# A change to a kernel

A Trainium2 kernel in raw Bass. Each change is traced through the code before it is run; then its result is given, and at the end why.

## The inputs

The reference program's inputs, by name, type and shape:

~~~text
x: float32 [16, 64, 256]
ctx_2048: float32 [16, 64, 256]
L0_xattn_wq: float32 [256, 256]
L0_xattn_bq: float32 [256]
L0_xattn_wkv: float32 [512, 256]
L0_xattn_bkv: float32 [512]
L0_xattn_wp: float32 [256, 256]
L0_xattn_bp: float32 [256]
L0_ffn_gate_weight: float32 [8, 256]
L0_ffn_gate_w: float32 [8, 176, 256]
L0_ffn_up_w: float32 [8, 176, 256]
L0_ffn_down_w: float32 [8, 256, 176]
L0_ffn_sh_gate_w: float32 [352, 256]
L0_ffn_sh_up_w: float32 [352, 256]
L0_ffn_sh_down_w: float32 [256, 352]
L1_xattn_Wq: float32 [256, 2048]
L1_xattn_Wk: float32 [256, 2048]
L1_xattn_Wv: float32 [256, 2048]
L1_xattn_Wo: float32 [2048, 256]
L1_ffn_W: float32 [256, 256]
L1_ffn_b: float32 [256]
L1_ffn_lora_A: float32 [8, 16, 256]
L1_ffn_lora_B: float32 [8, 256, 16]
L1_ffn_gate_w: float32 [8, 256]
L1_ffn_gate_b: float32 [8]
L2_xattn_Wh: float32 [2, 128, 128]
L2_xattn_wg_w: float32 [256, 256]
L2_xattn_wo_w: float32 [256, 256]
L2_xattn_gn_gamma: float32 [256]
L2_xattn_gn_beta: float32 [256]
L2_ffn_Wg: float32 [256, 8]
L2_ffn_W1: float32 [8, 256, 704]
L2_ffn_W3: float32 [8, 256, 704]
L2_ffn_W2: float32 [8, 704, 256]
L3_ffn_W_q: float32 [256, 128]
L3_ffn_keys: float32 [2, 64, 64]
L3_ffn_down_embed: float32 [512, 256]
L3_ffn_up_embed: float32 [512, 256]
L3_ffn_gate_w: float32 [256, 1024]
L3_ffn_up_w: float32 [256, 1024]
L3_ffn_down_w: float32 [1024, 256]
~~~

## The kernel

This version passes the check below. Parts that the changes do not touch are left out, as marked.

~~~python
import itertools
from contextlib import ExitStack, contextmanager
import concourse.bass as bass
import numpy as np
from concourse import mybir
F32 = mybir.dt.float32
I32 = mybir.dt.int32
U32 = mybir.dt.uint32
ALU = mybir.AluOpType
ACT = mybir.ActivationFunctionType
AX = mybir.AxisListType
P = 128
T = 1024
D = 256
KB = D // P
NT = T // P
# ... lines 17 to 23 left out
EXPERTS = 8
TILES = 2 * T // P + EXPERTS - 1
# ... lines 26 to 31 left out
        self.eng, self.sem, self.passed, self.base, self.n = eng, sem, passed, 0, 0
# ... lines 33 to 54 left out
class Core:
    def __init__(self, nc, ctx, dram):
        self.nc, self.ctx, self.dram = nc, ctx, dram
# ... lines 58 to 60 left out
    def sb(self, name, shape, dt=F32):
        return self.ctx.enter_context(self.nc.sbuf_tensor(name, shape, dt))
    def sem(self, name):
        return self.ctx.enter_context(self.nc.semaphore(name))
# ... lines 65 to 79 left out
    def take(self, *dims, dt=F32, rows=P):
        n = int(np.prod(dims))
        assert self.at + n <= self.width, (self.at, n, self.width)
        ap = self.buf[0:rows, self.at:self.at + n]
        self.at += n
        if dt != F32:
            ap = ap.bitcast(dt)
        if len(dims) > 1:
            names = "abcde"[:len(dims)]
            ap = ap.rearrange(f"p ({' '.join(names)}) -> p {' '.join(names)}",
                              **{c: d for c, d in zip(names[1:], dims[1:])})
        return ap
def bc(ap, axis, n):
    shape = list(ap.shape)
    return ap.unsqueeze(axis).broadcast_to(shape[:axis] + [n] + shape[axis:])
# ... lines 95 to 112 left out
    k.zeros = k.sb("zeros", [P, P])
    k.half = k.sb("half", [P, 1])
    k.strip8 = k.sb("strip8", [P, 4])
    k.strip1 = k.sb("strip1", [P, 4])
    k.col8 = k.sb("col8", [P, 4, 32])
    k.strips = k.sb("strips", [P, 2, 4, 4])
    k.strip_ok = k.sem("strip_ok")
    k.bank = k.ctx.enter_context(nc.psum_tensor("bank", [P, 8, 512], F32))
    k.big = k.sb("big", [P, 38200])
# ... lines 122 to 125 left out
    k.moe, k.moe_at = None, None
# ... lines 127 to 139 left out
def constants(k):
    def pool(e):
# ... lines 142 to 150 left out
        e.memset(k.zeros[:, :], 0.0).then_inc(k.const, 1)
# ... lines 152 to 190 left out
def ln_stats_dve(e, k, ch, t, p):
    ch.step_fixed(e.bn_stats(k.st[p][:, :], k.X[:, t, :]))
    ch.step(e.bn_aggr(k.mv[p][:, :], k.st[p][:, :]))
    e.tensor_scalar(k.ve[p][:, :], k.mv[p][:, 1:2], LN_EPS, None, ALU.add).then_inc(k.ln_var, 1)
# ... lines 195 to 211 left out
def ln_tiles_dve(e, k, ch, at0, free=None, then=None):
# ... lines 213 to 230 left out
        ins = e.transpose(k.bank[:, b, kb * P:(kb + 1) * P], k.xs[p][:, kb * P:(kb + 1) * P],
                          k.ident[:, :])
    ins.then_inc(k.xt_ps, 1)
def ln_copy_act(e, k, at, dst, b):
    e.wait_ge(k.xt_ps, at + 1 + CREDIT)
    e.copy(dst, k.bank[:, b, 0:D].rearrange("p (k m) -> p k m", k=KB)).then_inc(k.xt_sb, 1)
def qdq_dve(e, ch, src, dst, s3):
    am, s, rs = s3[:, 0:1], s3[:, 1:2], s3[:, 2:3]
    ch.step(e.tensor_reduce(am, src, AX.X, ALU.max, apply_absolute_value=True))
# ... lines 240 to 245 left out
def mm(e, out, pairs, start=True, stop=True):
    for n, (a, b) in enumerate(pairs):
        ins = e.matmul(out, a, b, start=start and n == 0, stop=stop and n == len(pairs) - 1)
    return ins
def attention_qdq(k, l):
    H, HD = 16, 16
    HP, RG, R = H // 2, 4, 32
    at0 = 8 * l
    done0 = LOADED + 8 * l
    A = Arena(k.arena_buf, 16200)
    W = Arena(k.early, 3472)
# ... lines 257 to 273 left out
    S = {n: k.sem("a0_" + n) for n in per_tile + ("wq_ld", "wk_ld", "wp_ld", "w_dq", "w_ps", "w_sb", "hd", "p_sb",
                                                 "pt_ps", "pt_sb")}
# ... lines 276 to 334 left out
    def dve(e):
        ch = k.chain(e, "dve")
# ... lines 337 to 343 left out
        def maxima(t):
            p = t % 2
            e.wait_ge(S["s_ps"], t + 1)
            s = k.bank[:, SC:SC + RG, 0:4 * SEQ].rearrange("p r (h m) -> p r h m", m=SEQ)
            m = mx[p].rearrange("p (r h) -> p r h", r=RG)
            ch.step(e.tensor_reduce(m, s, AX.X, ALU.max))
            e.tensor_tensor(pr[p], s, bc(m, 3, SEQ), ALU.subtract).then_inc(S["d_sb"], 1)
# ... lines 351 to 358 left out
        def result(t):
            e.wait_ge(S["y_ps"], t + 1)
# ... lines 361 to 371 left out
        e.tensor_tensor(bkm, bc(odd, 1, KB), bc(bqk[:, 2:4], 2, 2), ALU.mult).then_inc(S["hd"], 1)
# ... lines 373 to 390 left out
    def act(e):
        def weights(w, b):
            e.wait_ge(S["w_ps"], w + 1)
            e.copy(wT[w], k.bank[:, b, :].rearrange("p (k m) -> p k m", k=KB)).then_inc(S["w_sb"], 1)
# ... lines 395 to 414 left out
        def exps(t):
            e.wait_ge(S["d_sb"], t + 1)
            for r in (0, 2):
                e.activation(pr[t % 2][:, r:r + 2], pr[t % 2][:, r:r + 2], ACT.Exp, scale=float(HD) ** -0.5)\
                    .then_inc(S["p_sb"], 1)
# ... lines 420 to 424 left out
        def values(t):
            e.wait_ge(S["v_ps"], t + 1)
            e.wait_ge(k.masks, masks0 + 11)
            if t >= 2:
                e.wait_ge(S["o_ps"], t - 1)
            for c in (0, 1):
                ins = e.copy(vbd[t % 2][half(c), :, :, c, 0:HD],
                             k.bank[half(c), V, 0:D].rearrange("p (b h d) -> p b h d", b=2, d=HD))
            ins.then_inc(S["v_cp"], 1)
        def out_rows(t):
            e.wait_ge(S["ot_ps"], t + 1)
            e.copy(oT[t % 2], k.bank[:, TO, 0:D].rearrange("p (k m) -> p k m", k=KB)).then_inc(S["ot_sb"], 1)
# ... lines 437 to 456 left out
    def pe(e):
        bank = k.bank
# ... lines 459 to 485 left out
        def values(t):
            if t >= 3:
                e.wait_ge(k.x_tile, done0 + t - 2)
            if t >= 1:
                e.wait_ge(S["v_cp"], t)
            for b in (0, 1):
                for kb in range(KB):
                    for c in (0, 1):
                        ins = e.matmul(bank[half(c), V, b * P:(b + 1) * P],
                                       k.CTXT[:, kb, t * P + b * SEQ:t * P + (b + 1) * SEQ],
                                       wv[:, kb, c * P:(c + 1) * P], start=kb == 0, stop=kb == KB - 1)
            ins.then_inc(S["v_ps"], 1)
# ... lines 498 to 534 left out
        def result(t):
# ... lines 536 to 539 left out
            mm(e, bank[:, V, D:2 * D], [(oT[t % 2][:, kb], wT[1][:, kb]) for kb in range(KB)]).then_inc(S["y_ps"], 1)
# ... lines 541 to 585 left out
def experts(k, l, F, chunk, row, base, shared_expert, prefix):
    E = EXPERTS
# ... lines 588 to 601 left out
    A = Arena(k.big[:, low:3384], 3384 - low)
# ... lines 603 to 615 left out
    A = Arena(k.big[:, low:3384], 3384 - low)
# ... lines 617 to 619 left out
    if shared_expert:
        A = Arena(k.big[:, 3384:16200], 16200 - 3384)
# ... lines 622 to 624 left out
        FS, FB = 352, (128, 128, 96)
# ... lines 626 to 635 left out
    if k.moe_at is None:
        S = {n: k.sem("m_" + n) for n in MOE_SEMS}
        k.moe, k.moe_at = S, {n: 0 for n in MOE_SEMS}
    S, start = k.moe, dict(k.moe_at)
    ends = dict(gate_ld=16 * (1 + 4 * shared_expert), wts=16 * 2 * E, xn_st=16 * NT, lg_ps=NT, mx=1, ex=1, mk=1, cnt=1,
                hot=2, inv_ps=1, inv_sb=1, inv_t=1, inv=1, eid=1, xgt_ps=TILES, xgt_sb=TILES, gu_ps=TILES, hs=TILES, h_sb=TILES,
                ht_ps=TILES, ht_act=TILES, ht_dve=TILES * (NB > 4), y_ps=TILES, y_sb=TILES, ga0=16 * NT, ga1=16 * NT,
                sh_ps=6, sh_s=6, sh_u=6, sh_h=6, shy_ps=NT, shy=NT)
    ends.update({f"xg{q}": 16 * len(range(q, TILES, RING)) for q in range(RING)})
    ends.update({f"y_st{q}": 16 * len(range(q, TILES, YS)) for q in range(YS)})
    k.moe_at = {n: start[n] + ends[n] for n in MOE_SEMS}
# ... lines 647 to 652 left out
    def after(e, name, n):
        e.wait_ge(S[name], start[name] + n)
    def tell(ins, name, n=1):
# ... lines 656 to 676 left out
    def pool(e):
        for t in range(NT):
            ln_rstd_pool(e, k, at0 + t, t % 2)
        if shared_expert:
            for n in range(6):
                after(e, "sh_u", n + 1)
                both = sh[0:FB[n % 3], n // 3, n % 3]
                tell(e.tensor_tensor(both, both, sg[n % 2][0:FB[n % 3]], ALU.mult), "sh_h")
        after(e, "inv", 1)
        after(e, "xn_st", 16 * NT)
        for s in range(TILES):
            if s >= RING:
                after(e, "xgt_ps", s - RING + 1)
            tell(e.indirect_dma_start(xg[:, s % RING], None, xn_d, bass.IndirectOffsetOnAxis(ap=inv[:, s:s + 1], axis=0)),
# ... lines 691 to 693 left out
        for t in range(NT):
            if t >= 2:
                e.wait_ge(k.x_tile, done0 + t - 1)
            for q in (0, 1):
                tell(e.indirect_dma_start(ya[:, 2 * (t % 2) + q], None, yg_d,
                                          bass.IndirectOffsetOnAxis(ap=idx[:, q, t:t + 1], axis=0)), f"ga{t % 2}", 16)
    def dve(e):
        ch = k.chain(e, "dve")
        for t in (0, 1):
            ln_stats_dve(e, k, ch, t, t)
# ... lines 704 to 706 left out
        for t in range(NT):
# ... lines 708 to 711 left out
            if t + 2 < NT:
                ln_stats_dve(e, k, ch, t + 2, p)
# ... lines 714 to 716 left out
        tell(e.tensor_tensor(LG, lg, bc(mxr, 2, E), ALU.subtract), "mx")
        after(e, "ex", 1)
        ch.step(e.tensor_reduce(smr, EX, AX.X, ALU.add))
        ch.step(e.reciprocal(rir, smr))
        ch.step(e.tensor_tensor(EX, EX, bc(rir, 2, E), ALU.mult))
        if shared_expert:
            ch.step(e.tensor_reduce(GS, EX.rearrange("p t (g e) -> p t g e", g=4), AX.X, ALU.max))
            rank_dve(e, ch, k, GM, GS, 4, ra, rb)
            ch.step(e.tensor_tensor(EX.rearrange("p t (g e) -> p t g e", g=4),
                                    EX.rearrange("p t (g e) -> p t g e", g=4), bc(GM, 3, 2), ALU.mult))
# ... lines 727 to 729 left out
        if not shared_expert:
            ch.step(e.tensor_reduce(smr, W8, AX.X, ALU.add))
            ch.step(e.reciprocal(rir, smr))
            ch.step(e.tensor_tensor(W8, W8, bc(rir, 2, E), ALU.mult))
# ... lines 734 to 736 left out
        for n, d in enumerate((1, 2, 4)):
# ... lines 738 to 741 left out
        for n, d in enumerate((1, 2, 4)):
# ... lines 743 to 747 left out
        ch.step(e.tensor_tensor(PRE, PRE, bc(bx, 1, NT), ALU.add))
# ... lines 749 to 756 left out
        ch.step(e.tensor_tensor(slot, bc(pt, 3, TILES), bc(bc(k.slot_no[:, :], 1, NT), 1, 2), ALU.is_equal))
        ch.step(e.tensor_tensor(slot, slot, bc(bc(k.token_no[:, :], 2, TILES), 1, 2), ALU.mult))
        for q in (0, 1):
            tell(e.tensor_tensor(hot[:, q], bc(pr[:, q], 2, P), bc(k.row_no[:, :], 1, NT), ALU.is_equal), "hot")
        after(e, "inv_ps", 1)
        tell(e.tensor_copy(invT[0:TILES], k.bank[0:TILES, INV, 0:P]), "inv_sb")
        after(e, "inv_t", 1)
        tell(e.tensor_copy(inv, k.bank[:, INV, P:P + TILES]), "inv")
        for d, w in ((pos[:, 0], wA), (pos[:, 1], wB)):
            ch.step(e.tensor_tensor(CN, DM, bc(d, 2, E), ALU.is_equal))
            ch.step(e.tensor_tensor(CN, CN, W8, ALU.mult))
            ch.step(e.tensor_reduce(w, CN, AX.X, ALU.add))
        ch.step(e.tensor_tensor(eq, bc(bend, 1, TILES), bc(k.slot_no[:, :], 2, E), ALU.is_le))
# ... lines 770 to 793 left out
        def result(s):
            after(e, "y_ps", s + 1)
# ... lines 796 to 798 left out
        for s in range(TILES):
# ... lines 800 to 804 left out
        for s in range(TILES - 1 - LAG, TILES):
# ... lines 806 to 812 left out
    def act(e):
        for t in range(NT):
# ... lines 815 to 818 left out
            e.copy(dst, k.bank[:, TURN + t % 2, 0:D].rearrange("p (k m) -> p k m", k=KB)).then_inc(k.xt_sb, 1)
        def shared(n):
# ... lines 821 to 825 left out
            tell(e.copy(sh[0:m, n // 3, n % 3], k.bank[0:m, b + 1, :]), "sh_u")
        after(e, "mx", 1)
        tell(e.activation(EX, LG, ACT.Exp), "ex")
# ... lines 829 to 831 left out
        def rows(s):
# ... lines 833 to 835 left out
            tell(e.copy(xgT[s % 2], k.bank[:, XT[s % 2], 0:D].rearrange("p (k m) -> p k m", k=KB)), "xgt_sb")
# ... lines 837 to 843 left out
        def turned(s):
            after(e, "ht_ps", s + 1)
            if s >= 1 + LAG:
                after(e, "y_ps", s - LAG)
            n = min(NB, 4)
            tell(e.copy(hT[s % 2][0:row, 0:n], k.bank[0:row, HT[s % 2], 0:n * P].rearrange("p (b m) -> p b m", m=P)),
# ... lines 850 to 855 left out
        for s in range(TILES + LAG):
            if s < TILES:
                gate(s)
            if s + 1 < TILES and not LAG:
# ... lines 860 to 862 left out
            if s + 1 < TILES and LAG:
# ... lines 864 to 866 left out
        for s in range(TILES - 1, TILES):
            store(s)
    def pe(e):
        bank = k.bank
# ... lines 871 to 878 left out
        def shared_down(t):
# ... lines 880 to 885 left out
            tell(mm(e, bank[:, SHY[t % 2], 0:D],
                    [(sh[0:n, t // 4, b, t % 4 * P:(t % 4 + 1) * P], shd[0:n, b]) for b, n in enumerate(FB)]), "shy_ps")
# ... lines 888 to 914 left out
        for q in (0, 1):
            after(e, "hot", q + 1)
            for t in range(NT):
                ins = e.matmul(bank[0:TILES, INV, 0:P], slot[:, q, t], hot[:, q, t], start=q == 0 and t == 0,
# ... lines 919 to 921 left out
        tell(e.transpose(bank[:, INV, P:P + TILES], invT[0:TILES], k.ident[0:TILES, 0:TILES]), "inv_t")
# ... lines 923 to 942 left out
        def gate_up(s):
# ... lines 944 to 946 left out
            for c in range(2 * NC):
# ... lines 948 to 951 left out
                if c == 0 and s + 1 < TILES:
# ... lines 953 to 964 left out
        def down(s):
# ... lines 966 to 973 left out
            tell(ins, "y_ps")
        place(0)
        turn(0)
        for s in range(TILES + 1 + LAG):
            if s < TILES:
                gate_up(s)
            if LAG and 1 <= s <= TILES:
# ... lines 981 to 983 left out
            if s + 1 < TILES:
                turn(s + 1)
            if not LAG and s < TILES:
# ... lines 987 to 990 left out
def attention_wide(k, l):
    H, HD = 16, 128
# ... lines 993 to 995 left out
    A = Arena(k.arena_buf, 16200)
# ... lines 997 to 1006 left out
    A = Arena(k.big[:, 8000:16200], 8200)
    kT = [A.take(T) for _ in range(FIRST)]
    v = [A.take(NT, HD) for _ in range(FIRST)]
    S = {n: k.sem("a2_" + n) for n in
         ("w0", "w1", "w2", "w3", "o0", "o1", "f_ps", "f_sb", "s_ps", "d_sb", "p_sb", "pb", "qk_ps", "qk_sb", "v_ps", "v_sb", "pt_ps",
          "pt_act", "pt_dve", "wo_ps", "wo_sb", "c_ps", "c_sb")}
    wsem, osem = [S["w0"], S["w1"], S["w2"], S["w3"]], [S["o0"], S["o1"]]
    g = k.dram
    masks0 = k.count_masks(1)
    QK0, VB, TB, CB, SB_ = 0, 2, 2, 4, 6
# ... lines 1017 to 1042 left out
    def dve(e):
        ch = k.chain(e, "dve")
        e.sem_inc(S["wo_sb"], 2)
        for t in (0, 1):
            ln_stats_dve(e, k, ch, t, t)
        for t in range(NT):
            ln_norm_dve(e, k, at0 + t, t, t % 2).then_inc(k.ln_out, 1)
            if t + 2 < NT:
                ln_stats_dve(e, k, ch, t + 2, t % 2)
# ... lines 1052 to 1058 left out
        def softmax(h):
# ... lines 1060 to 1062 left out
            e.tensor_tensor(s_sb, s, bc(mx, 2, SEQ), ALU.subtract).then_inc(S["d_sb"], 1)
# ... lines 1064 to 1066 left out
            e.tensor_tensor(pb[0:64, :, 0], s_sb[0:64], bc(ri[0:64], 2, SEQ), ALU.mult)
            e.tensor_tensor(pb[64:128, :, 1], s_sb[64:128], bc(ri[64:128], 2, SEQ), ALU.mult).then_inc(S["pb"], 1)
# ... lines 1069 to 1073 left out
        def pT_copy(h):
            e.wait_ge(S["pt_ps"], h + 1)
            e.tensor_copy(pT[:, 4:8], k.bank[:, TB + 1, :].rearrange("p (t m) -> p t m", m=P))\
# ... lines 1077 to 1091 left out
    def act_first(e):
        for h in range(FIRST):
            e.wait_ge(S["f_ps"], 2 * h + 1)
            e.copy(v[h], k.bank[:, first_bank(2 * h):first_bank(2 * h) + 2, :].rearrange("p b (t d) -> p (b t) d", d=HD))\
                .then_inc(S["f_sb"], 1)
            e.wait_ge(S["f_ps"], 2 * h + 2)
            e.copy(kT[h], k.bank[:, first_bank(2 * h + 1):first_bank(2 * h + 1) + 2, :].rearrange("p b n -> p (b n)"))\
                .then_inc(S["f_sb"], 1)
    def act(e):
        for t in range(NT):
            ln_copy_act(e, k, at0 + t, k.XNT[:, :, t * P:(t + 1) * P], t % 2)
        def qk_copy(h):
            for n in range(2 if h < FIRST else 4):
# ... lines 1105 to 1107 left out
                else:
                    ins = e.copy(kT[h % FIRST][:, (n - 2) * HALF:(n - 1) * HALF], k.bank[:, QK0 + n % 2, :])
# ... lines 1110 to 1113 left out
        def rest(h):
            e.wait_ge(S["pt_ps"], h + 1)
            e.copy(pT[:, 0:4], k.bank[:, TB, :].rearrange("p (t m) -> p t m", m=P)).then_inc(S["pt_act"], 1)
            e.wait_ge(S["c_ps"], h + 1)
            e.copy(cT, k.bank[:, CB:CB + 2, :].rearrange("p b n -> p (b n)")).then_inc(S["c_sb"], 1)
# ... lines 1119 to 1127 left out
    def values(e, h, b):
        for t in range(NT):
            ins = mm(e, k.bank[:, b + t // 4, (t % 4) * HD:(t % 4 + 1) * HD],
                     [(k.CTXT[:, kb, t * P:(t + 1) * P], w3[h % FIRST][:, 2, kb]) for kb in range(KB)])
        return ins
    def pe_first(e):
        for h in range(FIRST):
            e.wait_ge(wsem[h], 16)
            for n in (2 * h, 2 * h + 1):
# ... lines 1137 to 1139 left out
                if n % 2 == 0:
                    ins = values(e, h, b)
# ... lines 1142 to 1146 left out
    def pe(e):
        bank = k.bank
# ... lines 1149 to 1152 left out
        def project(h):
# ... lines 1154 to 1160 left out
            if h >= FIRST:
                values(e, h, VB).then_inc(S["v_ps"], 1)
        def scores(h):
            e.wait_ge(S["qk_sb"], qk_at(h + 1) + 2)
            for t in range(NT):
                for b in (0, 1):
                    c = slice((2 * t + b) * SEQ, (2 * t + b + 1) * SEQ)
# ... lines 1168 to 1170 left out
        def turn_p(h):
            e.wait_ge(S["pb"], h + 1)
            for t in range(NT):
                ins = e.transpose(bank[:, TB + t // 4, (t % 4) * P:(t % 4 + 1) * P],
# ... lines 1175 to 1214 left out
        self.sem, self.names = sem, names
# ... lines 1216 to 1223 left out
def lora_mixture(k, l):
    E, R = EXPERTS, 16
    at0, done0 = 8 * l, LOADED + 8 * l
    A = Arena(k.arena_buf, 16200)
    W = Arena(k.late[:, 2100:4100], 2000)
    ga = W.take(KB, E + E * R)
# ... lines 1230 to 1233 left out
    ex = [A.take(1, E) for _ in (0, 1)]
# ... lines 1235 to 1237 left out
    xa = [A.take(E, R) for _ in (0, 1)]
    xaT = [A.take(P) for _ in (0, 1)]
    tmp = [A.take(D) for _ in (0, 1)]
    ld = k.sem("l3_ld")
# ... lines 1242 to 1244 left out
    g = k.dram
    def sp(e):
        for dst, src in ((ga, g["l3_ga"]), (wt, g["l3_w"]), (lb, g["l3_b"]),
                         (bias, g["l3_bias"].partition_broadcast(P)), (gb, g["l3_gb"].partition_broadcast(P))):
            e.dma_start(dst, src).then_inc(ld, 16)
# ... lines 1250 to 1253 left out
    def dve(e):
        ch = k.chain(e, "dve")
        e.wait_ge(ld, 16 * 5)
        def body(i, ahead):
            for p in (0, 1):
# ... lines 1259 to 1261 left out
                dve_.done(e.tensor_scalar(ex[p][:, 0], lg[p][:, 0], m1[p], None, ALU.subtract))
                rank_dve(e, ch, k, mk[p], lg[p], E, ra, rb)
            for p in (0, 1):
                act_.wait(e, i, p, "exp")
                ch.step(e.tensor_tensor(ex[p], ex[p], mk[p], ALU.mult))
                ch.step(e.tensor_reduce(m1[p], ex[p], AX.X, ALU.add))
                ch.step(e.reciprocal(m1[p], m1[p]))
                ch.step(e.tensor_scalar(ex[p][:, 0], ex[p][:, 0], m1[p], None, ALU.mult))
                dve_.done(e.tensor_tensor(xa[p], k.bank[:, 4 * p + 1, E:E + E * R].rearrange("p (e r) -> p e r", r=R),
                                          bc(ex[p][:, 0], 2, R), ALU.mult))
# ... lines 1272 to 1279 left out
    def act(e):
        for i in tiles(e):
            for p in (0, 1):
                ln_copy_act(e, k, i * 2 + (at0 + p), k.xT[p][:, :, :], 4 * p)
            for p in (0, 1):
                dve_.wait(e, i, p, "shift")
                act_.done(e.activation(ex[p], ex[p], ACT.Exp))
            for p in (0, 1):
                pe_.wait(e, i, p, "turn")
                act_.done(e.copy(xaT[p], k.bank[:, 4 * p + 3, 0:P]))
    def pe(e):
        bank = k.bank
        e.wait_ge(ld, 16 * 5)
        for i in tiles(e):
# ... lines 1294 to 1296 left out
            for p in (0, 1):
                e.wait_ge(k.xt_sb, i * 2 + (at0 + p + 1 + CREDIT))
                pe_.done(mm(e, bank[:, 4 * p + 1, 0:E + E * R], [(k.xT[p][:, kb], ga[:, kb]) for kb in range(KB)]))
# ... lines 1300 to 1307 left out
def retention(k, l):
    H, HD = 2, 128
    at0, done0 = 8 * l, LOADED + 8 * l
    A = Arena(k.arena_buf, 16200)
    W = Arena(k.late[:, 4100:6900], 2800)
# ... lines 1313 to 1324 left out
    ld = k.sem("r4_ld")
# ... lines 1326 to 1335 left out
    SB_ = 3
    g = k.dram
    def sp(e):
        for dst, src in ((wh, g["r4_wh"]), (wg, g["r4_wg"]), (wo, g["r4_wo"]), (dn, g["r4_decay"]),
                         (gam, g["r4_gamma"].partition_broadcast(P)), (bet, g["r4_beta"].partition_broadcast(P))):
            e.dma_start(dst, src).then_inc(ld, 16)
# ... lines 1342 to 1354 left out
    def dve(e):
        ch = k.chain(e, "dve")
        e.wait_ge(ld, 16 * 6)
        def body(i, ahead):
            for p in (0, 1):
                pe_.wait(e, i, p, "qk")
                dve_.done(e.tensor_copy(kd[p], bc(k.bank[:, 4 * p + 2, 0:2 * P]
# ... lines 1362 to 1397 left out
    def act(e):
        for i in tiles(e):
            for p in (0, 1):
                ln_copy_act(e, k, i * 2 + (at0 + p), k.xT[p][:, :, :], 4 * p)
            for p in (0, 1):
                pe_.wait(e, i, p, "qk")
                act_.done(e.copy(qs[p], k.bank[:, 4 * p + 1, 0:2 * P].rearrange("p (h m) -> p h m", h=H)))
        for i in tiles(e):
            for p in (0, 1):
                pe2.wait(e, i, p, "turn")
                act2.done(e.copy(yT[p], k.bank[:, 4 * p + 1, 0:D].rearrange("p (k m) -> p k m", k=KB)))
    def pe(e):
        bank = k.bank
        e.wait_ge(ld, 16 * 6)
        S = bank[:, SB_, 0:H * SEQ]
        e.matmul(S, k.zeros[:, 0:P], k.zeros[:, 0:H * SEQ], start=True, stop=False)
# ... lines 1414 to 1439 left out
        e.matmul(S, k.zeros[:, 0:P], k.zeros[:, 0:H * SEQ], start=False, stop=True).then_inc(one, 1)
# ... lines 1441 to 1460 left out
        for i in range(NT // 2 - 1):
            project(i)
            outs(i + 1)
        project(NT // 2 - 1)
    return dict(sp=sp, pool=pool, dve=dve, act=act, pe=pe)
def decay_masks(heads, n):
    gam = np.float32(1.0) - np.float32(2.0) ** (np.float32(-5.0) - np.arange(heads, dtype=np.float32))
    idx = np.arange(n, dtype=np.float32)
    expo = idx[None, :] - idx[:, None]
    d = np.where(expo[None] <= 0, gam[:, None, None].astype(np.float64) ** expo[None], 0.0)
    d = d / np.sqrt(d.sum(axis=-1))[:, None, :]
    return d.astype(np.float32).transpose(2, 0, 1)
def feature_attention(k, l):
    G = 8
    J = 4
    R = 32
    RG = P // R
# ... lines 1478 to 1484 stand in the diff
    A_, B_ = 0, 1
# ... lines 1486 to 1493 stand in the diff
    nT = [A.take(D) for _ in (0, 1)]
    cv = [A.take(KB, GT, R) for _ in (0, 1)]
    pt = [B.take(RG, 2, D) for _ in (0, 1)]
    vs, od = A.take(2 * D), A.take(2 * D)
# ... lines 1498 to 1503 stand in the diff
        return u // UNITS, u % UNITS // 2, u % 2
    def strips(pair):
# ... lines 1506 to 1524 stand in the diff
            if t >= 2:
                after(e, "v_ps", UNITS * (t - 1))
            for kb in range(KB):
                src = k.CTXT[:, kb, t * P:(t + 1) * P].rearrange("p (h j c) -> p h j c", j=2, c=G)
                for j in (0, 1):
                    ins = e.tensor_copy(places(t % 2)[:, kb * G:(kb + 1) * G, j, 2 * G * j:2 * G * j + G], src[:, :, j])
# ... lines 1531 to 1537 stand in the diff
        ln_rstd_pool(e, k, at0 + 1, 1)
        for p in (0, 1):
# ... lines 1540 to 1554 stand in the diff
            if t >= 2:
                after(e, "s_ps", STEPS * UNITS * (t - 1))
                after(e, "xm", t - 1)
            ln_norm_dve(e, k, at0 + t, t, t % 2).then_inc(k.ln_out, 1)
        def top(u, r):
            t, b, jp = halves(u)
            step = STEPS * u + r
# ... lines 1562 to 1568 stand in the diff
            after(e, "od", t + 1)
            ch.step(e.reciprocal(rec, od[:, D:2 * D]))
            e.tensor_tensor(tmp, od[:, 0:D], rec, ALU.mult).then_inc(S["v_sb"], 1)
        def final(t):
            after(e, "v_sb", t + 1)
            e.tensor_tensor(k.X[:, t, :], k.X[:, t, :], tmp, ALU.add).then_inc(k.x_tile, 1)
        e.wait_ge(k.masks, masks0 + 2)
        for t in (0, 1):
            ln_stats_dve(e, k, ch, t, t)
            norm(t)
        for u in range(AHEAD):
            for r in range(RG):
                top(u, r)
        for u in range(NU):
            t = u // UNITS
# ... lines 1584 to 1596 stand in the diff
        final(NT - 1)
    def act(e):
# ... lines 1599 to 1609 stand in the diff
                r = slice(strips(pair)[0], strips(pair)[1] + 1)
                e.activation(pt[u % 2][:, r].rearrange("p r j n -> p r (j n)"), k.bank[:, r, :], ACT.Exp,
                             scale=float(G) ** -0.5).then_inc(S["ex"], 1)
        def sums(t):
            after(e, "v_ps", UNITS * (t + 1))
            if t > 0:
                after(e, "o_ps", t)
            e.copy(vs, k.bank[:, VB, :]).then_inc(S["vs"], 1)
        def sorted_out(t):
            after(e, "o_ps", t + 1)
            if t > 0:
# ... lines 1621 to 1635 stand in the diff
        bank = k.bank
        def scores(u, r):
            t, b, jp = halves(u)
            step = STEPS * u + r
            if u % UNITS == 0 and r == 0:
                e.wait_ge(k.ln_out, at0 + t + 1)
                after(e, "cm", t + 1)
            if step >= SBN:
                after(e, "mx", step - SBN + 1)
            q = slice(r * R, (r + 1) * R)
            e.matmul(bank[:, SBK + step % SBN, :], k.xs[t % 2][q, b * P:(b + 1) * P],
                     cm[t % 2][q, 2 * jp:2 * jp + 2].rearrange("p j n -> p (j n)"), start=True, stop=True)\
                .then_inc(S["s_ps"], 1)
# ... lines 1649 to 1676 stand in the diff
        def values(u, j):
            t, nb, jp = halves(u)
            if j == 0:
                after(e, "ex", 2 * u + 2)
                if u % UNITS == 0:
                    after(e, "cv", t + 1)
                    if t > 0:
                        after(e, "vs", t)
            for r in range(RG):
                ins = e.matmul(bank[r * R:(r + 1) * R, VB, jp * D:(jp + 1) * D], cv[t % 2][:, nb, r * J + 2 * jp + j],
                               pt[u % 2][:, r, j], start=nb == 0 and jp == 0 and j == 0,
                               stop=nb == 1 and j == 1, skip_group_check=True)
# ... lines 1689 to 1694 stand in the diff
                for jp in (0, 1):
                    ins = e.matmul(bank[:, OB, part * D:(part + 1) * D], sel[:, 2 * part + jp],
# ... lines 1697 to 1703 stand in the diff
            if u == UNITS - 1:
                turn_maxima(0)
        for u in range(NU):
            t = u // UNITS
            more = u + AHEAD < NU
            if more:
                scores(u + AHEAD, 0)
# ... lines 1711 to 1724 stand in the diff
            if u > 0:
                values(u - 1, 1)
        values(NU - 1, 0)
        values(NU - 1, 1)
        sort(NT - 1)
    return dict(sp=sp, pool=pool, dve=dve, act=act, pe=pe)
def peer_mlp(k, l):
    I = 1024
    K, TOP, NE = PEER_KEYS, PEER_TOP, PEER_EXPERTS
    RD, HALF = 64, T // 2
    IB, EB, UB = I // P, NE // P, 4
    MINE, SETS = 4, (0, 2, 6)
    at0, done0 = 8 * l, LOADED + 8 * l
    A, A2 = Arena(k.arena_buf, 16200), Arena(k.late, 8800)
    W = Arena(k.early, 13200)
    wq = W.take(KB, P)
    keys = W.take(2, K)
# ... lines 1742 to 1751 left out
    m0, m1, m8, ex = [W.take(NT, TOP) for _ in range(4)]
# ... lines 1753 to 1759 left out
    names = ("ld", "xd", "xp", "q_ps", "q_sb", "k_ps", "r_sb", "g_ps", "silu", "h", "e_ps", "e_sb", "top", "exp",
             "ix", "near", "oh", "sum", "w", "wt_ps", "he", "o_ps", "st")
    S = {n: k.sem("p7_" + n) for n in names}
    g = k.dram
# ... lines 1764 to 1767 left out
    def sp(e):
        e.wait_ge(k.x_tile, LOADED + 8 * min(l, 6))
        for dst, src in ((wq, g["p7_q"]), (keys, g["p7_keys"]), (wgu, g["p7_gu"]), (de, g["p7_de"]),
                         (ue, g["p7_ue"]), (dn, g["p7_dn"])):
            e.dma_start(dst, src).then_inc(S["ld"], 16)
# ... lines 1773 to 1795 left out
    def dve(e):
        ch = k.chain(e, "dve")
        for t in (0, 1):
            ln_stats_dve(e, k, ch, t, t)
        for t in range(NT):
            p = t % 2
            ln_norm_dve(e, k, at0 + t, t, p).then_inc(k.ln_out, 1)
            if t + 2 < NT:
                ln_stats_dve(e, k, ch, t + 2, p)
# ... lines 1805 to 1816 left out
        def both(b):
            r = slice(UB * b, UB * b + UB)
            ch.step(e.tensor_tensor(alls, bc(m0[:, r], 3, TOP), bc(m1[:, r], 2, TOP), ALU.add))
# ... lines 1820 to 1824 left out
            e.tensor_tensor(ex[:, r], m8[:, r], bc(m8[:, r, 0], 2, TOP), ALU.subtract).then_inc(S["top"], 1)
# ... lines 1826 to 1828 left out
        def places(b):
            r = slice(UB * b, UB * b + UB)
# ... lines 1831 to 1834 left out
            for at, f in ((fa, f0), (fb, f1)):
                ch.step(e.tensor_tensor(pick, bc(at[:, r], 3, TOP), bc(bc(eight, 1, TOP), 1, UB), ALU.is_equal))
                ch.step(e.tensor_tensor(pick, pick, bc(f[:, r], 2, TOP), ALU.mult))
# ... lines 1838 to 1842 left out
            ch.step(e.tensor_reduce(sm[:, r], ex[:, r], AX.X, ALU.add))
            ch.step(e.reciprocal(ri[:, r], sm[:, r]))
            e.tensor_tensor(w8[:, r], ex[:, r], bc(ri[:, r], 2, TOP), ALU.mult).then_inc(S["ix"], 1)
# ... lines 1846 to 1858 left out
        def weighted(u):
            e.wait_ge(S["wt_ps"], u + 1)
            e.wait_ge(S["e_sb"], EB * (u // UB + 1))
            c = slice(u % UB * P, (u % UB + 1) * P)
# ... lines 1863 to 1872 left out
        for b in (0, 1):
            sides(b)
            product(3 * b + 1)
            both(b)
# ... lines 1877 to 1918 left out
    def act(e):
        def turned(t):
# ... lines 1921 to 1923 left out
            e.copy(dst, k.bank[:, TURN + t % 2, 0:D].rearrange("p (k x h) -> p k h x", k=KB, h=2)).then_inc(k.xt_sb, 1)
# ... lines 1925 to 1932 left out
        def exp(b):
            r = slice(UB * b, UB * b + UB)
            e.wait_ge(S["top"], b + 1)
            e.activation(ex[:, r], ex[:, r], ACT.Exp).then_inc(S["exp"], 1)
        def hot(n, pair):
            for m in range(n, n + pair):
# ... lines 1939 to 1946 left out
            for m in range(n, n + pair):
                u, c = m // MINE, m % MINE
                e.wait_ge(S["near"], m + 1)
                e.activation(OB[u % 2][:, c], away[m % 2], ACT.Relu, bias=w8[:, u, c:c + 1], scale=-2.0)\
# ... lines 1951 to 1956 left out
        for n in (0, 1):
            e.wait_ge(S["q_ps"], n + 1)
            e.copy(qT[:, HALF * n:HALF * n + HALF].rearrange("p (j x h) -> p j h x", j=2, h=2),
                   k.bank[:, QB + n, :].rearrange("p (j h x) -> p j h x", j=2, h=2)).then_inc(S["q_sb"], 1)
        for h in (0, 1):
            e.wait_ge(S["k_ps"], h + 1)
            e.copy(rs[:, h], k.bank[:, QB + h, :].rearrange("p (u c) -> p u c", c=2 * K)).then_inc(S["r_sb"], 1)
# ... lines 1964 to 1991 left out
    def pe(e):
        bank = k.bank
# ... lines 1994 to 2030 left out
        def down(u):
# ... lines 2032 to 2035 left out
            c = slice(u % UB * P, (u % UB + 1) * P)
            for b in range(IB):
                e.matmul(bank[:, OUT + u % 2, 0:D], hT[:, u // UB, b, c], dn[:, b], start=b == 0, stop=False)
        def down_e(u):
            e.wait_ge(S["he"], u + 1)
            c = slice(u % UB * P, (u % UB + 1) * P)
# ... lines 2042 to 2046 left out
        e.wait_ge(S["ld"], 16 * 6)
# ... lines 2048 to 2056 left out
        for h in (0, 1):
            r = slice(RD * h, RD * h + RD)
# ... lines 2059 to 2091 left out
def later_layers(a, rows, cols):
    def packed(w):
        return w.reshape(w.shape[0], -1, P, w.shape[2]).transpose(0, 2, 1, 3)
# ... lines 2095 to 2098 left out
    g["m1_gu"] = packed(np.concatenate([a["L0_ffn_gate_w"], a["L0_ffn_up_w"]], axis=1).transpose(0, 2, 1))
    g["m1_d"] = a["L0_ffn_down_w"].transpose(0, 2, 1)
    g["m5_gate"] = rows(a["L2_ffn_Wg"])
    g["m5_gu"] = packed(np.concatenate([a["L2_ffn_W1"], a["L2_ffn_W3"]], axis=2))
    g["m5_d"] = np.pad(a["L2_ffn_W2"], ((0, 0), (0, 64), (0, 0)))
    heads = [a["L1_xattn_" + n].reshape(KB, P, 16, P).transpose(2, 1, 0, 3) for n in ("Wq", "Wk", "Wv")]
    g["a2_qkv"] = np.stack(heads, axis=2)
    g["a2_o"] = a["L1_xattn_Wo"].reshape(16, P, D)
    lora_a = a["L1_ffn_lora_A"].reshape(-1, D)
    g["l3_ga"] = rows(np.concatenate([a["L1_ffn_gate_w"], lora_a], axis=0).T)
    g["l3_w"] = rows(a["L1_ffn_W"].T)
    g["l3_b"] = a["L1_ffn_lora_B"].transpose(0, 2, 1).reshape(-1, D)
    g["l3_bias"], g["l3_gb"] = a["L1_ffn_b"], a["L1_ffn_gate_b"]
    g["r4_wh"] = a["L2_xattn_Wh"].transpose(1, 0, 2)
    g["r4_wg"], g["r4_wo"] = rows(a["L2_xattn_wg_w"]), rows(a["L2_xattn_wo_w"])
    g["r4_gamma"], g["r4_beta"] = a["L2_xattn_gn_gamma"], a["L2_xattn_gn_beta"]
    g["r4_decay"] = np.tile(decay_masks(2, SEQ), (2, 1, 1))
    g["p7_q"] = rows(a["L3_ffn_W_q"])
    g["p7_keys"] = np.tile(a["L3_ffn_keys"].transpose(1, 0, 2), (2, 1, 1))
    gu = np.stack([a["L3_ffn_gate_w"].reshape(D, 2, 512), a["L3_ffn_up_w"].reshape(D, 2, 512)], axis=2)
    g["p7_gu"] = gu.reshape(KB, P, 4, 512).transpose(1, 0, 2, 3)
    g["p7_de"], g["p7_ue"], g["p7_dn"] = rows(a["L3_ffn_down_embed"].T), rows(a["L3_ffn_up_embed"]), rows(a["L3_ffn_down_w"])
# ... lines 2121 to 2130 stand in the diff
        dram = dict(dram, xn=nc.dram_tensor("xn", (T, D), F32, kind="Internal").ap(),
                    yg=nc.dram_tensor("yg", (TILES * P, D), F32, kind="Internal").ap(),
                    xd=nc.dram_tensor("xd", (T, D), F32, kind="Internal").ap(), out=out)
        k = shared(nc, ctx, dram)
        stages = [constants(k)] + [MAKERS[l](k, n) for n, l in enumerate(which)]
        out_st = k.sem("out_st")
        block = ctx.enter_context(nc.Block())
        def run(e, who):
            for n, s in enumerate(stages):
                if who + "_first" in s:
                    s[who + "_first"](e)
                if n > 1 and who != "sp":
                    e.wait_ge(k.x_tile, LOADED + 8 * (n - 1))
                if who in s:
                    s[who](e)
        @block.sync
        def _(e):
            xr = dram["x"].rearrange("(t p) d -> p t d", p=P)
# ... lines 2149 to 2168 left out
def laid_out(a):
    def rows(w):
        return w.reshape(-1, P, w.shape[1]).transpose(1, 0, 2)
    def cols(v):
        return v.reshape(-1, P).T
    ctx = a["ctx_2048"].reshape(T, D)
    g = dict(x=a["x"].reshape(T, D), ctx=ctx, ctxT=rows(ctx.T))
    g["wq"], g["wp"] = rows(a["L0_xattn_wq"]), rows(a["L0_xattn_wp"])
    g["wkT"], g["wvT"] = rows(a["L0_xattn_wkv"][:D].T), rows(a["L0_xattn_wkv"][D:].T)
    g["bqk"] = np.concatenate([cols(a["L0_xattn_bq"]), cols(a["L0_xattn_bkv"][:D])], axis=1)
    spread = np.zeros((2, SEQ, 8, 2, 16), np.float32)
    for c in (0, 1):
        spread[c, :, :, c] = a["L0_xattn_bkv"][D:].reshape(8, 2, 16)[:, c]
    by_half = np.arange(D).reshape(8, 2, 16).transpose(1, 0, 2).reshape(D)
    g["wvT"], g["bv"], g["bp"] = g["wvT"][:, :, by_half], spread.reshape(P, 8, 2, 16), a["L0_xattn_bp"]
    g.update(later_layers(a, rows, cols))
    return g
def kernel(**inputs):
    import concourse.bacc as bacc
    from concourse.bass_utils import run_bass_kernel_spmd
    a = {n: np.asarray(v) for n, v in inputs.items()}
    nc = bacc.Bacc("TRN2", target_bir_lowering=False, num_devices=1)
    arrays, dram = {}, {}
    for name, v in laid_out(a).items():
        arrays[name] = np.ascontiguousarray(v)
        dram[name] = nc.dram_tensor(name, v.shape, mybir.dt.from_np(v.dtype), kind="ExternalInput").ap()
    out = nc.dram_tensor("out", (T, D), F32, kind="ExternalOutput").ap()
    program(nc, dram, out)
    r = run_bass_kernel_spmd(nc, [arrays], core_ids=[0])
    return r.results[0]["out"].reshape(a["x"].shape)
~~~

## The check

Each version is built for the chip and then run in the instruction-level simulator with its race detector on. The run must end, and the outputs must be finite and agree with the reference within bounds. A version can fail by a data race, a semaphore race, a deadlock, NaN or inf, wrong values, a read of memory that it has not written, or a refusal by the build. The simulator fills memory that was never written with NaN and refuses most reads of bytes that still belong to an earlier tile.

## Change 1, to the kernel above

~~~diff
--- before.py
+++ after.py
@@ -1478,7 +1478,7 @@
     GT = P // G
     UNITS = 4
     NU = UNITS * NT
-    AHEAD = UNITS + 1
+    AHEAD = UNITS + 2
     STEPS = 4
     TB, SBK, SBN, VB = 0, 4, 3, 7
     NTB, OB = TB + 2, TB + 3
@@ -1486,8 +1486,8 @@
     at0, done0 = 8 * l, LOADED + 8 * l
     masks0 = k.count_masks(10)
     A, B = Arena(k.big[:, 3384:16200], 16200 - 3384), Arena(k.late, 8800)
-    cr, tables = A.take(NT, D), A.take(8, P)
-    sel, ind = tables[:, 0:4], tables[:, 4:8]
+    cr, sel = A.take(NT, 2, D), A.take(4, P)
+    tm = [A.take(J, D) for _ in (0, 1)]
     xm = [B.take(J, D) for _ in (0, 1)]
     cm = [B.take(J, D) for _ in (0, 1)]
     nm = [A.take(2, P) for _ in (0, 1)]
@@ -1498,6 +1498,8 @@
     rec, tmp = A.take(D), A.take(D)
     names = ("ld", "cm", "xm", "cv", "s_ps", "mx", "nt_ps", "nm", "t_ps", "ex", "v_ps", "vs", "o_ps", "od", "v_sb")
     S, start = k.again(names)
+    for n in ("tm", "less", "sel"):
+        S[n], start[n] = k.sem("f6_" + n), 0
     def after(e, name, n):
         e.wait_ge(S[name], start[name] + n)
     def halves(u):
@@ -1506,19 +1508,26 @@
         return (0, 1) if pair == A_ else (2, 3)
     def sp(e):
         e.wait_ge(k.moe["y_ps"], k.moe_at["y_ps"] - TILES + NT)
-        e.dma_start(cr, k.dram["ctx"].rearrange("(t p) d -> p t d", p=P)).then_inc(S["ld"], 16)
-        e.dma_start(tables, k.dram["f6_tables"]).then_inc(S["ld"], 16)
+        e.dma_start(cr, k.dram["f6_keys"]).then_inc(S["ld"], 16)
+        e.wait_ge(k.moe["y_ps"], k.moe_at["y_ps"] - TILES + 2 * NT)
+        e.dma_start(sel, k.dram["f6_tables"]).then_inc(S["sel"], 16)
     def pool(e):
         def keys(t):
             if t >= 2:
                 after(e, "s_ps", STEPS * UNITS * (t - 1))
-            e.tensor_tensor(cm[t % 2], bc(cr[:, t], 1, J), bc(k.strip8[:, :], 2, D), ALU.mult).then_inc(S["cm"], 1)
+            e.tensor_tensor(cm[t % 2].rearrange("p (v j) d -> p v j d", j=2), bc(cr[:, t], 2, 2),
+                            bc(k.strip8[:, :].rearrange("p (v j) -> p v j", j=2), 3, D), ALU.mult).then_inc(S["cm"], 1)
         def queries(t):
             e.wait_ge(k.ln_out, at0 + t + 1)
             if t >= 2:
                 after(e, "t_ps", 2 * UNITS * (t - 1))
             e.tensor_tensor(xm[t % 2], bc(k.xs[t % 2][:, :], 1, J), bc(k.strip8[:, :], 2, D), ALU.mult)\
                 .then_inc(S["xm"], 1)
+        def less(t):
+            for jp in (0, 1):
+                after(e, "tm", 2 * t + jp + 1)
+                both = xm[t % 2][:, 2 * jp:2 * jp + 2]
+                e.tensor_tensor(both, both, tm[t % 2][:, 2 * jp:2 * jp + 2], ALU.add).then_inc(S["less"], 1)
         def places(p):
             return cv[p].rearrange("p k (h j) c -> p (k h) j c", j=2)
         def values(t):
@@ -1531,7 +1540,7 @@
             ins.then_inc(S["cv"], 1)
         for p in (0, 1):
             e.memset(nm[p], 0.0).then_inc(k.masks, 1)
-        after(e, "ld", 32)
+        after(e, "ld", 16)
         keys(0)
         ln_rstd_pool(e, k, at0, 0)
         queries(0)
@@ -1540,15 +1549,18 @@
             for j in (0, 1):
                 e.memset(places(p)[:, :, j, 2 * G * (1 - j):2 * G * (2 - j)], 0.0).then_inc(k.masks, 1)
                 e.memset(places(p)[:, :, j, 2 * G * j + G:2 * G * j + 2 * G], 1.0).then_inc(k.masks, 1)
-        values(0)
         keys(1)
         queries(1)
+        less(0)
+        values(0)
         values(1)
         for t in range(2, NT):
             keys(t)
             ln_rstd_pool(e, k, at0 + t, t % 2)
+            less(t - 1)
             queries(t)
             values(t)
+        less(NT - 1)
     def dve(e):
         ch = k.chain(e, "dve")
         def norm(t):
@@ -1562,7 +1574,8 @@
             if t >= 2 and u % UNITS == 0 and r == 0:
                 after(e, "nt_ps", t - 1)
             after(e, "s_ps", step + 1)
-            e.tensor_reduce(nm[t % 2][:, b, r * R + 2 * jp:r * R + 2 * jp + 2],
+            c = r * R + 2 * G * (1 - jp)
+            e.tensor_reduce(nm[t % 2][:, b, c:c + 2 * G:G],
                             k.bank[:, SBK + step % SBN, :].rearrange("p (j n) -> p j n", j=2), AX.X, ALU.max,
                             negate=True).then_inc(S["mx"], 1)
         def quotient(t):
@@ -1584,13 +1597,12 @@
             if u + AHEAD < NU:
                 for r in range(RG):
                     top(u + AHEAD, r)
+            if u % UNITS == 0 and t + 2 < NT:
+                ln_stats_dve(e, k, ch, t + 2, t % 2)
             if u % UNITS == 1 and t + 2 < NT:
-                ln_stats_dve(e, k, ch, t + 2, t % 2)
-            if u % UNITS == 2:
-                if t + 2 < NT:
-                    norm(t + 2)
-                if t > 0:
-                    quotient(t - 1)
+                norm(t + 2)
+            if u % UNITS == 2 and t > 0:
+                quotient(t - 1)
             if u % UNITS == 3 and t > 0:
                 final(t - 1)
         quotient(NT - 1)
@@ -1599,11 +1611,19 @@
         e.sem_inc(k.xt_sb, NT)
         def maxima(t):
             after(e, "nt_ps", t + 1)
+            if t > 0:
+                after(e, "tm", 2 * t)
+            e.copy(nT[t % 2], k.bank[:, NTB, 0:D]).then_inc(S["nm"], 1)
+        def placed(t, jp):
+            after(e, "nm", t + 1)
             if t >= 2:
-                after(e, "t_ps", 2 * UNITS * (t - 1))
-            e.copy(nT[t % 2], k.bank[:, NTB, 0:D]).then_inc(S["nm"], 1)
-        def exps(u):
-            for n, pair in enumerate((B_, A_)):
+                after(e, "less", 2 * (t - 2) + jp + 1)
+            for j in (2 * jp, 2 * jp + 1):
+                ins = e.activation(tm[t % 2][:, j], nT[t % 2], ACT.Identity,
+                                   scale=k.strip8[:, (j + 2) % J:(j + 2) % J + 1])
+            ins.then_inc(S["tm"], 1)
+        def exps(u, pairs):
+            for n, pair in pairs:
                 after(e, "t_ps", 2 * u + n + 1)
                 if u >= 2 and n == 0:
                     after(e, "v_ps", u - 1)
@@ -1621,15 +1641,23 @@
                 after(e, "v_sb", t)
             e.copy(od, k.bank[:, OB, :]).then_inc(S["od"], 1)
         maxima(0)
+        placed(0, 0)
+        placed(0, 1)
         for u in range(NU):
             t = u // UNITS
-            exps(u)
+            more = t + 1 < NT
+            exps(u, ((0, B_),))
+            if u % UNITS == 2 and more:
+                maxima(t + 1)
+            exps(u, ((1, A_),))
+            if u % UNITS == 2 and more:
+                placed(t + 1, 0)
+            if u % UNITS == 3 and more:
+                placed(t + 1, 1)
             if u % UNITS == 0 and t > 0:
                 sums(t - 1)
             if u % UNITS == 1 and t > 0:
                 sorted_out(t - 1)
-            if u % UNITS == UNITS - 1 and t + 1 < NT:
-                maxima(t + 1)
         sums(NT - 1)
         sorted_out(NT - 1)
     def pe(e):
@@ -1649,28 +1677,24 @@
         def turned(u, pair):
             t, nb, jp = halves(u)
             if u % UNITS == 0 and pair == B_:
-                after(e, "xm", t + 1)
-                after(e, "nm", t + 1)
+                after(e, "less", 2 * t + 1)
+            if u % UNITS == 1 and pair == B_:
+                after(e, "less", 2 * t + 2)
+            if u % UNITS == 3 and pair == B_ and t + 1 < NT:
+                after(e, "nm", t + 2)
             if u % UNITS == 2 and t > 0 and pair == B_:
                 after(e, "od", t)
             if u > 0:
                 after(e, "ex", 2 * u - (1 if pair == B_ else 0))
             for r in strips(pair):
                 q = slice(r * R, (r + 1) * R)
-                e.matmul(bank[:, TB + r, :], cr[q, t, nb * P:(nb + 1) * P],
-                         xm[t % 2][q, 2 * jp:2 * jp + 2].rearrange("p j n -> p (j n)"), start=True, stop=True)
-        def less(u, pair):
-            t, nb, jp = halves(u)
-            for j in (0, 1):
-                for r in strips(pair):
-                    q = slice(r * R, r * R + J)
-                    ins = e.matmul(bank[:, TB + r, j * D:(j + 1) * D], ind[q, 2 * jp + j], nT[t % 2][q, :],
-                                   start=False, stop=True, skip_group_check=True)
+                ins = e.matmul(bank[:, TB + r, :], cr[q, t, jp, nb * P:(nb + 1) * P],
+                               xm[t % 2][q, 2 * jp:2 * jp + 2].rearrange("p j n -> p (j n)"), start=True, stop=True)
             ins.then_inc(S["t_ps"], 1)
         def turn_maxima(t):
             after(e, "mx", STEPS * UNITS * (t + 1))
             if t > 0:
-                after(e, "ex", 2 * UNITS * t - 1)
+                after(e, "ex", 2 * UNITS * t - 3)
             for b in (0, 1):
                 ins = e.transpose(bank[:, NTB, b * P:(b + 1) * P], nm[t % 2][:, b, :], k.ident[:, :])
             ins.then_inc(S["nt_ps"], 1)
@@ -1689,6 +1713,8 @@
             if j == 1:
                 ins.then_inc(S["v_ps"], 1)
         def sort(t):
+            if t == 0:
+                after(e, "sel", 16)
             after(e, "vs", t + 1)
             after(e, "ex", 2 * UNITS * (t + 1) + (3 if t + 1 < NT else 0))
             for part in (0, 1):
@@ -1697,7 +1723,7 @@
                                    vs[:, jp * D:(jp + 1) * D], start=jp == 0, stop=jp == 1, skip_group_check=True)
             ins.then_inc(S["o_ps"], 1)
         e.sem_inc(k.xt_ps, NT)
-        after(e, "ld", 32)
+        after(e, "ld", 16)
         for u in range(AHEAD):
             for r in range(RG):
                 scores(u, r)
@@ -1711,14 +1737,12 @@
                 scores(u + AHEAD, 1)
             turned(u, B_)
             turned(u, A_)
-            less(u, B_)
-            less(u, A_)
             if more:
                 scores(u + AHEAD, 2)
                 scores(u + AHEAD, 3)
             if u > 0:
                 values(u - 1, 0)
-            if u % UNITS == UNITS - 1 and t + 1 < NT:
+            if u % UNITS == 2 and t + 1 < NT:
                 turn_maxima(t + 1)
             if u % UNITS == 1 and t > 0:
                 sort(t - 1)
@@ -2121,10 +2145,11 @@
     sel = np.zeros((2, 2, 4, 2, 2, 8, 4, 2, 2, 8), np.float32)
     for part, jp, r, j, c in itertools.product(range(2), range(2), range(4), range(2), range(8)):
         sel[part, jp, r, j, part, c, r, jp, j, c] = 1.0
-    ind = np.tile(np.eye(4, dtype=np.float32), (8, 1)).reshape(8, 4, 4)
-    ind = np.concatenate([ind[0:1], np.zeros((7, 4, 4), np.float32)]).reshape(32, 4)
-    ind = np.repeat(np.tile(ind, (4, 1))[:, :, None], P, axis=2)
-    g["f6_tables"] = np.concatenate([sel.reshape(4, P, P).transpose(1, 0, 2), ind], axis=1)
+    g["f6_tables"] = sel.reshape(4, P, P).transpose(1, 0, 2)
+    ctx = np.repeat(a["ctx_2048"].reshape(NT, 4, 4, 8, 1, D), 2, axis=4)
+    for v in (0, 1):
+        ctx[:, :, 2 - 2 * v:4 - 2 * v, 0, v] = 1.0
+    g["f6_keys"] = ctx.reshape(NT, P, 2, D).transpose(1, 0, 2, 3)
     return g
 def program(nc, dram, out, which=range(LAYERS)):
     with ExitStack() as ctx:
~~~

### Trace

1. Hunks in order.
 - `AHEAD` goes from 5 to 6.
 - `cr` becomes `[NT,2,D]`, `sel` stands alone, `tm` (two `[J,D]`) is new, `ind` goes.
 - Semaphores `tm`, `less` and `sel` are added.
 - sp: `cr` loads from `f6_keys`. `sel` loads on its own semaphore after a later `y_ps` wait.
 - pool: `keys` reads two variants of `cr`. `less(t)` adds `tm` into `xm`. The order changes and `ld` is 16.
 - dve: `top` writes strided columns of `nm`; `ln_stats_dve` and `norm` move one unit earlier.
 - act: `placed` is new, `exps` is split by pair, `maxima` moves to unit 2.
 - pe: `turned` signals `t_ps` itself and PE's `less` goes. `turn_maxima` moves to unit 2, bank `NTB`=2. `sort(0)` waits for `sel`.
 - host: the `ind` table goes and `f6_keys` is added.

2. Space, in fp32 columns. A: `cr` 4096, `sel` 512, `tm` 2048, `nm` 512, `nT` 512, `cv` 2048, `vs`+`od` 1024, `rec`+`tmp` 512. The sum is 11264 of 12816. B is unchanged at 4096+4096=8192 of 8800. Both fit. A starts at column 3384 of `big`, so the early loads touch columns 3384 to 7992. Engines other than sp enter the layer only after `e.wait_ge(k.x_tile, LOADED + 8 * (n - 1))`. Whether layer 5 uses those columns before its 8th or 16th `y_ps` lies in omitted lines.

3. Does the arithmetic still subtract the maximum? For r, jp=0, `c = r*32+16`, so columns +16 and +24 of `nm` receive j=0 and 1. For jp=1, columns +0 and +8 receive j=2 and 3. The last slice, r=3 and jp=0, is 112:128:8, which is in bounds. After the transpose those are rows of `nT`; all other rows come from `e.memset(nm[p], 0.0)`. `placed` scales by `strip8[:, (j+2)%J]`: j=0 takes strip 2, whose only nonzero row is +16. j=2 takes strip 0, row +0. On the host, `ctx[:, :, 2 - 2 * v:4 - 2 * v, 0, v] = 1.0` puts ones at row 0 of strips 2,3 for v=0 and of strips 0,1 for v=1. `turned` uses `cr[q, t, jp, ...]`, so 1 times minus the maximum enters the sum. As `queries` writes it, `xm[j]` is nonzero only in strip j, where variant j//2 still holds the context. `cm` pairs variant v with j=2v, 2v+1, so scores see no ones. The values agree.

4. Shapes. `bc(cr[:, t], 2, 2)` is [P,2,2,D]; the strip operand is [P,2,2] broadcast to D; the output matches. Three free dims are also used by `slot` in the passing text. The scale operand of `placed` is a [P,1] pointer, which the Trainium skill's ScalarE page allows. GpSimd touches only SBUF in `less`. `tm` is wholly written, 4×256 per tile, before `after(e, "tm", 2*t+jp+1)` passes.

5. Bank 2 (`NTB`). `turn_maxima(1)` at u=2 waits `ex` ≥ 8-3=5, which is the B_ exponent of u=2 (2·2+1). ACT runs that, then `maxima(1)` on `nt_ps` ≥ 2, before its A_ exponent. PE's next write of bank 2 is `turned(3, B_)`, which waits `nm` ≥ 2. In general u=4t+2 gives 2u+1=8(t+1)-3, an exact match. Bank 3: `sort(0)` at u=5 waits `ex` ≥ 11, B_ of u=5, and `turned(6,B_)` waits `od` ≥ 1. No overlap.

6. Are the counts of `t_ps` kept? Each `turned` call now increments once, so B_ gives 2u+1 and A_ gives 2u+2. `exps` waits 2u+n+1 with pairs (0,B_) and (1,A_). This agrees, and `queries(t)` with 8(t-1) covers all units of tile t-2.

7. Does it deadlock at the start? Pool runs `keys(0)`, rstd 0, `queries(0)`, a second rstd, memsets, `keys(1)`, `queries(1)`, `less(0)`. PE runs scores 0..3, `turn_maxima(0)` on `mx` ≥ 16, then scores 4,5, needing `cm` ≥ 2, which is posted before `less(0)` blocks. ACT copies and places; `less` reaches 2. `turned(0,B_)` needs 1 and `turned(1,B_)` needs 2. It moves.

8. Steady state. PE u=2 opens with scores(8), needing `ln_out` 3 and `cm` 3. `norm(2)` runs at DVE u=1; its statistics come from u=0, and its rstd from Pool at t=2 ahead of `less(1)`. `keys(2)` is also ahead of `less(1)`. `turn_maxima(1)` needs `mx` 32, the tops through u=7, which AHEAD=6 has issued at u=1. `placed(1,0)` then lets `less(1)` go. At t=3, `rstd(3)` follows `values(2)`, which needs `v_ps` 4 from PE u=4. DVE asks for it at u=5 and PE's scores(12) at u=6. No cycle appears.
 Last trip: `less(7)` waits `tm` 15 and 16 from ACT u=26 and 27. Pool passed `values(7)` at `v_ps` 24, which PE posts in u=24. PE needs `less` 15 at u=28. It ends.

9. Reuse. `nT[t%2]`: `maxima(t)` waits `tm` ≥ 2t, so every earlier `placed` is done. `placed` waits `nm` t+1 for its own engine's copy. `tm`: `placed(t≥2)` waits `less` 2(t-2)+jp+1. `nm`: top of tile t≥2 waits `nt_ps` t-1. `xs`: `norm(t)` waits `s_ps` and `xm` t-1. All closed.

10. Is `xm` safe between `queries(t)` and `less(t)`? Both are on GpSimd. `less` reads and writes in place what `queries` wrote, and waits only for `tm`. The `tm` chain runs through `nt_ps`, `mx`, `s_ps` and `cm`, none of which is `queries(t)`. So no semaphore orders the two. The Trainium skill's GPSIMD page says core k serves partitions 16k to 16k+15 of every instruction and starts the next after finishing its share; the stated hazard is reading partitions a different core wrote. Both operands span the same partitions with no cross-partition move, so each core reads only its own bytes. The ordering holds on that page; a stricter detector would call this a race.

11. ACT reads `strip8` here; DVE built it in `constants`, and `mx`→`nt_ps`→`nm` orders that read. `sel` is read only by PE after `after(e, "sel", 16)`, and its `y_ps` target, 16 of 23 tiles, is reachable. Three extra semaphores count against the 256 on the core, of which some are reserved; the total cannot be formed from the printed lines.

12. No certain fault emerges. The riskiest access is the in-place `e.tensor_tensor(both, both, tm...)` after `queries`, closed by the per-core order of GpSimd on unchanged partitions. The larger early `cr` load comes second and rests on omitted lines. The forecast is a pass, with a data race on `xm` as the main alternative.

Verdict before the run: it passes the check (chance of passing: 66 in 100).

### Result

The version failed with a data race.

~~~text
RaceCondition: Single-core race (core 0)
READ(big) without proper synchronization with prior op WRITE(big) which is Pool instruction #286, but this READ is only synchronized with Pool instructions through #285.
Prior Instruction I-897 :  PL TensorTensor wait:S[a0_v_sb]>=56 out=[dt.float32@big_set+30424:[[38200, 128], [1, 1024]]] in=[dt.float32@xs1_set:[[256, 128], [0, 4], [1, 256]], dt.float32@strip8_set:[[4, 128], [1, 4], [0, 256]]] op=AluOpType.mult  update:S[a0_ot_sb]++1
Current Instruction I-904 :  PL TensorTensor wait:S[f6_tm]>=15 out=[dt.float32@big_set+30424:[[38200, 128], [1, 512]]] in=[dt.float32@big_set+30424:[[38200, 128], [1, 512]], dt.float32@big_set+9016:[[38200, 128], [1, 512]]] op=AluOpType.add  update:S[f6_less]++1
~~~

## Trying a fix

Step 10 found it: I-897 is `queries(7)`, Pool #286 on `xm`, and I-904 is `less(7)`, jp=0, waiting only `f6_tm>=15`. The repair must make `less(t)` wait for the increment that `queries(t)` already posts on `xm`.

~~~diff
--- before.py
+++ after.py
@@ -1525,4 +1525,5 @@
                 .then_inc(S["xm"], 1)
         def less(t):
+            after(e, "xm", t + 1)
             for jp in (0, 1):
                 after(e, "tm", 2 * t + jp + 1)
~~~

`queries(t)` posts the increment of `xm` numbered t+1 earlier on Pool, so the new wait orders the in-place add behind that write and cannot deadlock. For `less(0)`, `queries(1)` may also have posted; its increment follows the counted one in the same queue. No space or semaphore is added. The race stood at the last tile, so little should remain hidden; what rests on left-out lines is the remaining risk. Chance of passing: 90 in 100.

The patched version passed the check.

The run confirms that the wait removes the reported race and that no second failure was hidden in this check; the patched version was not run on a chip. The patch cures the fault. It stands on every trip although the message names the last tile only: at t=7 it keeps `less(7)` from starting while `queries(7)` still finishes, and for t from 1 to 6 it adds no order that the printed waits did not already give. The try's "must" is too strong, since on those trips a wait chain from a later Pool instruction served as well. The printed lines show no other place to mend.

## Why change 1 failed

The rule comes from the message: the checker counts a Pool read as ordered after an earlier Pool write only through a wait or an explicit drain, not queue order. Before the change no Pool instruction read `xm`; PE did, behind `after(e, "xm", t + 1)`.

Only the checker objects, as far as the Trainium skill's GPSIMD page goes: both operands start at partition 0 and cover the same 128 rows, so each core reads what it wrote.

The trace in hindsight. Step 10 wrote "So no semaphore orders the two.", which is true of the last tile, and then closed on per-core order; step 12 forecast a pass. It let the chip's per-core rule stand for the race detector. The check names that detector as a separate judge, and the passing code chains dependent steps on one engine with `ch.step(...)` and semaphores, a sign that queue order was not relied on.

The step also ran no trip. For t from 1 to 6 its sentence is false: `keys(t + 1)` follows `queries(t)` on Pool and posts `cm`, PE waits for that count in the first `scores` of tile t+1 before `turn_maxima(t)`, and `nt_ps`, `nm` and `tm` carry the order to `less(t)`. At t=0 the order likely comes through `ln_rstd_pool` of tile 1 and `norm(1)`; the helper bodies are left out. At t=7 there is no next tile and only `values(7)` stands between, and its `after(e, "v_ps", UNITS * (t - 1))` = 24 reaches only tile 5. Step 12 repeated the error by calling the access closed. Step 4 also overstates: when the wait for jp=0 passes, only two of the four slices of `tm` need be written, but those are the two that `less` then reads. The sums and counts of steps 2 and 5 to 8 hold on recount.

To carry over. When a change adds a GpSimd instruction that reads what an earlier GpSimd instruction wrote, in place or not, look on every trip, the last included, for a chain of semaphore waits that starts at that write's increment or at one posted by a later compute instruction of the same queue, or for an explicit drain between the two. Answer separately what the race detector accepts and what the cores do.
